# A change to a kernel

A Trainium2 kernel in Tile for eight cores. Each change is traced through the code before it is run; then its result is given, and at the end why.

## The inputs

From the reference program:

~~~python
kernel_name = 'mk_seq_preln_d1_jaxref_r4_7a8758'
~~~

The reference program's inputs, by name, type and shape, before any split over the cores:

~~~text
L0_attn_x_bld: bfloat16 [2, 2048, 256]
L0_attn_Wq: bfloat16 [256, 16, 64]
L0_attn_Wkv_down: bfloat16 [256, 64]
L0_attn_Wk_up: bfloat16 [64, 16, 64]
L0_attn_Wv_up: bfloat16 [64, 16, 64]
L0_attn_Wout: bfloat16 [16, 64, 256]
L0_ffn_router_W: bfloat16 [2, 256, 6]
L0_ffn_router_b: bfloat16 [2, 6]
L0_ffn_gate_bias: bfloat16 [2, 6]
L0_ffn_exp_Wup: bfloat16 [6, 256, 256]
L0_ffn_exp_bup: bfloat16 [6, 256]
L0_ffn_exp_Wg: bfloat16 [6, 256, 256]
L0_ffn_exp_bg: bfloat16 [6, 256]
L0_ffn_exp_Wdown: bfloat16 [6, 256, 256]
L0_ffn_exp_bdown: bfloat16 [6, 256]
L0_ffn_share_Wup: bfloat16 [256, 512]
L0_ffn_share_bup: bfloat16 [512]
L0_ffn_share_Wg: bfloat16 [256, 256]
L0_ffn_share_bg: bfloat16 [256]
L0_ffn_share_Wdown: bfloat16 [256, 256]
L0_ffn_share_bdown: bfloat16 [256]
L0_ffn_norm_w: bfloat16 [2, 256]
~~~

## The kernel

This version passes the check below.

~~~python
import concourse.bass as bass
from concourse import mybir
from concourse.kernels.custom_comms.mesh import tile_mesh_allgather_device
BF = mybir.dt.bfloat16
F = mybir.dt.float32
R = mybir.dt.float32r
H = mybir.dt.float16
AF = mybir.ActivationFunctionType
ALU = mybir.AluOpType
AX = mybir.AxisListType
GROUPS = [list(range(8))]
NE = 6
ET = mybir.EngineType
def input_shard_spec():
    return {"L0_attn_x_bld": ("core_a", None, None)}
def kernel(tc, ins, outs):
    nc = tc.nc
    A = {k.replace("L0_attn_", "").replace("L0_ffn_", ""): v for k, v in ins.items()}
    out = outs[0]
    x = A["x_bld"]
    pid = nc.partition_id()
    jj = pid % 4
    with (
        tc.manual_schedule(engines={ET.PE, ET.Activation, ET.DVE, ET.Pool}),
        tc.sbuf_pool(name="w", bufs=1) as W,
        tc.sbuf_pool(name="wk", bufs=2) as wk,
        tc.sbuf_pool(name="sm", bufs=4) as sm,
        tc.psum_pool(name="ps_f", bufs=2) as ps_f,
    ):
        with (
            tc.sbuf_pool(name="ap", bufs=1) as AP,
            tc.sbuf_pool(name="pp", bufs=4) as ppool,
            tc.psum_pool(name="ps_s", bufs=2) as ps_s,
            tc.psum_pool(name="ps_o", bufs=2) as ps_o,
        ):
            xT = AP.tile([128, 2, 2048], BF, name="xT")
            xt = AP.tile([128, 16, 256], BF, name="xt")
            xtv = x.rearrange("b (k p) d -> b p k d", p=128)
            wqT = AP.tile([128, 8, 256], BF, name="wqT")
            wkv = AP.tile([128, 2, 64], BF, name="wkv")
            wku = AP.tile([64, 1024], BF, name="wku")
            xo = W.tile([128, 4, 256], BF, name="xo")
            xv = x.rearrange("b (t i f) d -> b i t f d", i=128, f=4)
            def load_rows(c):
                nc.sync.dma_start(out=xt[:, 4 * c:4 * c + 4, :], in_=xtv[0, :, 4 * c:4 * c + 4, :])
            def load_cols(c):
                nc.scalar.dma_start_transpose(out=xT[:, :, 512 * c:512 * c + 512], in_=x[0, 512 * c:512 * c + 512, :])
            load_rows(0)
            load_cols(0)
            nc.sync.dma_start(out=wkv[:], in_=A["Wkv_down"].rearrange("(k p) c -> p k c", p=128))
            nc.scalar.dma_start_transpose(out=wqT[:], in_=A["Wq"].rearrange("d h c -> d (h c)"))
            nc.sync.dma_start(out=wku[:], in_=A["Wk_up"].rearrange("c h k -> c (h k)"))
            nc.sync.dma_start(out=xo[:], in_=xv[0, :, :, bass.ds(jj, 1), :].rearrange("i t f d -> i t (f d)"))
            load_rows(1)
            for c in range(1, 4):
                load_cols(c)
            wvu = AP.tile([64, 1024], BF, name="wvu")
            nc.sync.dma_start(out=wvu[:], in_=A["Wv_up"].rearrange("c h k -> c (h k)"))
            wo = AP.tile([128, 8, 256], BF, name="wo")
            nc.sync.dma_start(out=wo[:], in_=A["Wout"].rearrange("(m a) k o -> (a k) m o", a=2))
            load_rows(2)
            load_rows(3)
            wgb = AP.tile([128, 14, 256], BF, name="wgb")
            nc.sync.dma_start(out=wgb[:, 12:14, :], in_=A["share_Wg"].rearrange("(k p) i -> p k i", p=128))
            wupT = AP.tile([128, 2, 1536], BF, name="wupT")
            supT = AP.tile([128, 4, 256], BF, name="supT")
            nc.sync.dma_start_transpose(out=supT[:], in_=A["share_Wup"][:, :])
            ewu = A["exp_Wup"].rearrange("e h i -> (e h) i")
            for c in range(3):
                nc.sync.dma_start(out=wgb[:, 4 * c:4 * c + 4, :], in_=A["exp_Wg"][2 * c:2 * c + 2, :, :].rearrange("e (k p) i -> p (e k) i", p=128))
                nc.sync.dma_start_transpose(out=wupT[:, :, 512 * c:512 * c + 512], in_=ewu[512 * c:512 * c + 512, :])
            rw = AP.tile([128, 2, 2, 6], BF, name="rw")
            nc.sync.dma_start(out=rw[:], in_=A["router_W"].rearrange("j (k p) e -> p j k e", p=128))
            bias_r = AP.tile([30, 128], BF, name="bias_r")
            nc.sync.dma_start(out=bias_r[0:12, :], in_=A["exp_bup"].rearrange("e (f p) -> (e f) p", p=128))
            nc.sync.dma_start(out=bias_r[12:24, :], in_=A["exp_bg"].rearrange("e (f p) -> (e f) p", p=128))
            nc.sync.dma_start(out=bias_r[24:28, :], in_=A["share_bup"].rearrange("(f p) -> f p", p=128))
            nc.sync.dma_start(out=bias_r[28:30, :], in_=A["share_bg"].rearrange("(f p) -> f p", p=128))
            bd = AP.tile([7, 256], BF, name="bd")
            nc.sync.dma_start(out=bd[0:6, :], in_=A["exp_bdown"][:, :])
            nc.sync.dma_start(out=bd[6:7, :], in_=A["share_bdown"].rearrange("(a o) -> a o", a=1))
            rb_b = W.tile([128, 12], BF, name="rb_b")
            nc.sync.dma_start(out=rb_b[:], in_=A["router_b"].rearrange("(a j) e -> a (j e)", a=1).to_broadcast([128, 12]))
            gb_b = W.tile([128, 12], BF, name="gb_b")
            nc.sync.dma_start(out=gb_b[:], in_=A["gate_bias"].rearrange("(a j) e -> a (j e)", a=1).to_broadcast([128, 12]))
            nw = W.tile([128, 512], BF, name="nw")
            nc.sync.dma_start(out=nw[:], in_=A["norm_w"].rearrange("(a j) e -> a (j e)", a=1).to_broadcast([128, 512]))
            wup = W.tile([128, 12, 256], R, name="wup")
            sup = W.tile([128, 2, 512], R, name="sup")
            wgm = W.tile([128, 16, 256], R, name="wgm")
            wd = W.tile([128, 14, 256], R, name="wd")
            def load_ffn(n):
                if n == 0:
                    nc.gpsimd.dma_start(out=sup[:], in_=A["share_Wup"].rearrange("(k p) i -> p k i", p=128))
                elif n == 4:
                    nc.gpsimd.dma_start(out=wd[:, 12:14, :], in_=A["share_Wdown"].rearrange("(k p) i -> p k i", p=128))
                else:
                    dst, nm, e0 = (wup, "exp_Wup", 2 * n - 2) if n < 4 else (wd, "exp_Wdown", 2 * n - 10)
                    nc.gpsimd.dma_start(out=dst[:, 2 * e0:2 * e0 + 4, :], in_=A[nm][e0:e0 + 2, :, :].rearrange("e (k p) i -> p (e k) i", p=128))
            idf = W.tile([128, 128], F, name="idf")
            nc.gpsimd.memset(idf[:], 0.0)
            nc.gpsimd.affine_select(out=idf[:], in_=idf[:], compare_op=ALU.not_equal, fill=1.0, base=0, pattern=[[-1, 128]], channel_multiplier=1)
            idb = AP.tile([128, 128], BF, name="idb")
            idh = W.tile([128, 128], H, name="idh")
            onesm = AP.tile([128, 128], BF, name="onesm")
            nc.vector.memset(onesm[:], 1.0 / 256)
            mhalf = W.tile([128, 4], F, name="mhalf")
            nc.vector.memset(mhalf[:], -0.5)
            bk = AP.tile([128, 8, 128], BF, name="bk")
            nc.vector.memset(bk[:], 0.0)
            nc.vector.tensor_copy(idb[:], idf[:])
            nc.vector.tensor_copy(idh[:], idf[:])
            lat1 = AP.tile([128, 16, 66], BF, name="lat1")
            nc.gpsimd.memset(lat1[:, :, 64:66], 1.0)
            tri = AP.tile([128, 32, 4], BF, name="tri")
            nc.gpsimd.memset(tri[:], 1.0)
            nc.gpsimd.affine_select(out=tri[:].rearrange("p u f -> p (u f)"), in_=tri[:].rearrange("p u f -> p (u f)"), compare_op=ALU.is_ge, fill=0.0, base=0, pattern=[[1, 128]], channel_multiplier=-1)
            mask = AP.tile([128, 32], BF, name="mask")
            nc.gpsimd.tensor_copy(mask[:], tri[:, :, bass.ds(jj, 1)].rearrange("p u f -> p (u f)"))
            pdiag = {}
            for r in (1, 2, 3):
                for k in range(2):
                    pdiag[r, k] = AP.tile([128, 2, 4, 128], BF, name=f"pd{r}_{k}")
            bv = AP.tile([128, 8, 128], BF, name="bv")
            def ff(shape, dt=F):
                return ps_f.tile(shape, dt, tag="ff", name="ff")
            def rsqrt(dst, src, mul, eps, n):
                ve = sm.tile([128, 4], F, tag="ve", name="ve")
                nc.vector.tensor_scalar(ve[:, 0:n], src, mul, eps, op0=ALU.mult, op1=ALU.add)
                nc.gpsimd.tensor_tensor(dst, ve[:, 0:n], mhalf[:, 0:n], op=ALU.pow)
            def stats(mv, src):
                st = sm.tile([128, 6], F, tag="st", name="st")
                nc.vector.bn_stats(st[:], src)
                nc.vector.bn_aggr(mv, st[:])
            qT = AP.tile([128, 4, 8, 128], H, name="qT")
            latT = AP.tile([128, 16, 128], H, name="latT")
            M = AP.tile([128, 2, 8, 128], H, name="M")
            wkc = AP.tile([128, 2, 2, 64], H, name="wkc")
            N = W.tile([128, 8, 256], H, name="N")
            mvo = sm.tile([128, 4, 2], F, tag="mvo", bufs=1, name="mvo")
            rso = sm.tile([128, 4], F, tag="rso", bufs=1, name="rso")
            early = [True]
            def copy2(dst, src):
                (nc.scalar.copy if early[0] else nc.vector.tensor_copy)(dst, src)
            def keys(c):
                mv = sm.tile([128, 4, 2], F, tag="mvk", name="mv")
                rs = sm.tile([128, 4], F, tag="rsk", name="rs")
                for i in range(4):
                    stats(mv[:, i, :], xt[:, 4 * c + i, :])
                    if i == 1:
                        yield
                rsqrt(rs[:], mv[:, :, 1], 1.0, 1e-5, 4)
                yield
                pl = ff([128, 4, 128])
                for i in range(4):
                    kt = 4 * c + i
                    for k in range(2):
                        nc.tensor.matmul(pl[:, i, :], xT[:, k, 128 * kt:128 * kt + 128], wkc[:, k, :, :].rearrange("p d c -> p (d c)"), start=(k == 0), stop=(k == 1))
                yield
                ld = wk.tile([128, 4, 128], H, tag="ld", name="ld")
                nc.vector.tensor_tensor(ld[:], pl[:], rs[:].unsqueeze(2).to_broadcast([128, 4, 128]), op=ALU.mult)
                nc.gpsimd.tensor_copy(lat1[:, 4 * c:4 * c + 4, 0:64], ld[:, :, 0:64])
                yield
                pt = ff([128, 4, 128], H)
                for i in range(4):
                    nc.tensor.transpose(pt[:, i, :], ld[:, i, :], idh[:])
                yield
                copy2(latT[:, 4 * c:4 * c + 4, :], pt[:])
            def q_block(t):
                xn = wk.tile([128, 256], H, tag="xn", name="xn")
                nc.vector.tensor_scalar(xn[:], xo[:, t, :], mvo[:, t, 0:1], rso[:, t:t + 1], op0=ALU.subtract, op1=ALU.mult)
                yield
                pt = ff([128, 2, 128], H)
                for k in range(2):
                    nc.tensor.transpose(pt[:, k, :], xn[:, 128 * k:128 * k + 128], idh[:])
                yield
                xnT = wk.tile([128, 2, 128], H, tag="xnT", name="xnT")
                copy2(xnT[:], pt[:])
                yield
                for q in range(2):
                    pq = ff([128, 4, 128])
                    for m in range(4):
                        for k in range(2):
                            nc.tensor.matmul(pq[:, m, :], M[:, k, 4 * q + m, :], xnT[:, k, :], start=(k == 0), stop=(k == 1))
                    yield
                    (nc.vector.tensor_copy if q == 0 else copy2)(qT[:, t, 4 * q:4 * q + 4, :], pq[:])
            def prep_out():
                nc.gpsimd.memset(bv[:], 0.0)
                pv = ff([128, 8, 64], BF)
                for m in range(8):
                    nc.tensor.transpose(pv[:, m, :], wvu[:, 128 * m:128 * m + 128], idb[0:64, 0:64])
                yield
                nc.vector.tensor_copy(bv[0:64, :, 0:64], pv[0:64, :, :])
                nc.vector.tensor_copy(bv[64:128, :, 64:128], pv[64:128, :, :])
                yield
                for q in range(4):
                    pn = ff([128, 2, 256])
                    for m in range(2):
                        nc.tensor.matmul(pn[:, m, :], bv[:, 2 * q + m, :], wo[:, 2 * q + m, :], start=True, stop=True)
                    yield
                    nc.vector.tensor_copy(N[:, 2 * q:2 * q + 2, :], pn[:])
            rwf = W.tile([128, 2, 2, 6], F, name="rwf")
            biasb = AP.tile([128, 30], BF, name="biasb")
            bias = W.tile([128, 30], F, name="bias")
            bgm = W.tile([128, 8, 2], F, name="bgm")
            bdr = W.tile([7, 256], H, name="bdr")
            iota = W.tile([128, 8], F, name="iota")
            def gblk(u):
                return 2 * u if u < 6 else 12
            def bup_col(u):
                return 2 * u if u < 6 else 24 + 2 * (u - 6)
            def prep_ffn():
                nc.vector.tensor_copy(rwf[:], rw[:])
                nc.gpsimd.iota(iota[:], pattern=[[1, 8]], base=0, channel_multiplier=0, allow_small_or_imprecise_dtypes=True)
                pb = ff([128, 30], BF)
                nc.tensor.transpose(pb[:], bias_r[:], idb[0:30, 0:30])
                nc.vector.tensor_copy(bdr[:], bd[:])
                yield
                nc.vector.tensor_copy(biasb[:], pb[:])
                nc.vector.tensor_copy(bias[:], biasb[:])
                yield
                pm = ff([128, 8, 2])
                for u in range(8):
                    for f in range(2):
                        for k in range(2):
                            c = bup_col(u) + k
                            nc.tensor.matmul(pm[:, u, f:f + 1], wgb[:, gblk(u) + k, 128 * f:128 * f + 128], biasb[:, c:c + 1], start=(k == 0), stop=(k == 1))
                    if u == 3:
                        yield
                yield
                nc.vector.tensor_tensor(bgm[:, 0:6, :], pm[:, 0:6, :], bias[:, 12:24].rearrange("p (u f) -> p u f", f=2), op=ALU.add)
                nc.vector.tensor_tensor(bgm[:, 6:8, :], pm[:, 6:8, :], bias[:, 28:30].unsqueeze(1).to_broadcast([128, 2, 2]), op=ALU.add)
            def merge():
                for u in [6, 7, 0, 1, 2, 3, 4, 5]:
                    pm = ff([128, 2, 256])
                    for hb in range(2):
                        for k in range(2):
                            lhs = wupT[:, k, 256 * u + 128 * hb:256 * u + 128 * hb + 128] if u < 6 else supT[:, 2 * (u - 6) + k, 128 * hb:128 * hb + 128]
                            nc.tensor.matmul(pm[:, hb, :], lhs, wgb[:, gblk(u) + k, :], start=(k == 0), stop=(k == 1))
                        yield
                    nc.vector.tensor_copy(wgm[:, 2 * u:2 * u + 2, :], pm[:])
            x2 = W.tile([128, 4, 256], F, name="x2")
            xf = W.tile([128, 4, 256], F, name="xf")
            xTf = [W.tile([128, 2, 256], F, name=f"xTf{X}") for X in range(2)]
            xTr = [W.tile([128, 2, 256], R, name=f"xTr{X}") for X in range(2)]
            OT = [W.tile([128, 8, 128], H, name=f"OT{i}") for i in range(2)]
            def turn(t):
                X, tb = divmod(t, 2)
                pt = ff([128, 2, 128])
                for k in range(2):
                    nc.tensor.transpose(pt[:, k, :], xf[:, t, 128 * k:128 * k + 128], idf[:])
                yield
                nc.vector.tensor_copy(xTf[X][:, :, 128 * tb:128 * tb + 128], pt[:])
                nc.gpsimd.tensor_copy(xTr[X][:, :, 128 * tb:128 * tb + 128], xTf[X][:, :, 128 * tb:128 * tb + 128])
            steps = []
            for t in range(4):
                order = [4 * t + r for r in range(4)] + list(range(4 * t))
                for g in range(2):
                    for n, kt in enumerate(order):
                        steps.append((t, g, kt, n == 0, n == len(order) - 1))
            S_of, P_of, O_of = {}, {}, {}
            def scores(i):
                t, g, kt, _, _ = steps[i]
                r = max(kt - 4 * t, 0)
                S = ps_s.tile([128, 2, 512], F, tag="S", name="S")
                for b in range(2):
                    nc.tensor.matmul(S[:, b, 0:4 * (128 - 32 * r)], latT[64 * b:64 * b + 64, kt, :], qT[64 * b:64 * b + 64, t, 4 * g:4 * g + 4, 32 * r:128], start=True, stop=True)
                S_of[i] = S
            def expo(i):
                t, g, kt, _, _ = steps[i]
                r = max(kt - 4 * t, 0)
                w = 128 - 32 * r
                S = S_of.pop(i)
                P = pdiag[r, g] if r else ppool.tile([128, 2, 4, 128], BF, tag="P", name="P")
                nc.scalar.activation(P[:, :, :, 32 * r:128], S[:, :, 0:4 * w].rearrange("p b (i q) -> p b i q", q=w), AF.Exp)
                if kt >= 4 * t:
                    strip = P[:].rearrange("p b i q -> p (b i) q")[:, :, 32 * r:32 * r + 32]
                    nc.vector.tensor_tensor(strip, strip, mask[:].unsqueeze(1).to_broadcast([128, 8, 32]), op=ALU.mult)
                P_of[i] = P
            def values(i):
                t, g, kt, first, last = steps[i]
                P = P_of.pop(i)
                for b in range(2):
                    if first:
                        O_of[b] = ps_o.tile([128, 4, 65], F, tag="O", name="O")
                    O = O_of[b]
                    for h in range(4):
                        nc.tensor.matmul(O[:, h, :], P[:, b, h, :], lat1[:, kt, 0:65], start=(first and h == 0), stop=last, skip_group_check=True)
            def epilogue(t, g):
                On = wk.tile([128, 4, 2, 64], H, tag="On", name="On")
                for b in range(2):
                    O = O_of[b]
                    rd = sm.tile([128, 4], F, tag="rd", name="rd")
                    nc.vector.reciprocal(rd[:], O[:, :, 64])
                    nc.vector.tensor_tensor(On[:, :, b, :], O[:, :, 0:64], rd[:].unsqueeze(2).to_broadcast([128, 4, 64]), op=ALU.mult)
                yield
                pt = ff([128, 4, 128], H)
                for i in range(4):
                    nc.tensor.transpose(pt[:, i, :], On[:, i, :, :].rearrange("p b c -> p (b c)"), idh[:])
                yield
                nc.vector.tensor_copy(OT[t % 2][:, 4 * g:4 * g + 4, :], pt[:])
                if g == 0:
                    return
                yield
                pj = ff([128, 256])
                for m in range(8):
                    nc.tensor.matmul(pj[:], OT[t % 2][:, m, :], N[:, m, :], start=(m == 0), stop=(m == 7))
                    if m == 3:
                        yield
                yield
                nc.vector.tensor_tensor(x2[:, t, :], pj[:], xo[:, t, :], op=ALU.add)
                mv = sm.tile([128, 2], F, tag="mvf", name="mv")
                rs = sm.tile([128, 1], F, tag="rsf", name="rs")
                stats(mv[:], x2[:, t, :])
                rsqrt(rs[:], mv[:, 1:2], 1.0, 1e-5, 1)
                yield
                yield
                nc.vector.tensor_scalar(xf[:, t, :], x2[:, t, :], mv[:, 0:1], rs[:, 0:1], op0=ALU.subtract, op1=ALU.mult)
                yield
                yield from turn(t)
            w_of = {}
            def gates(j, X):
                pg = ff([128, 2, 6])
                for tb in range(2):
                    for k in range(2):
                        nc.tensor.matmul(pg[:, tb, :], xTf[X][:, k, 128 * tb:128 * tb + 128], rwf[:, j, k, :], start=(k == 0), stop=(k == 1))
                yield
                gt = sm.tile([128, 2, 6], F, tag="gt", name="gt")
                nc.vector.tensor_tensor(gt[:], pg[:], rb_b[:, 6 * j:6 * j + 6].unsqueeze(1).to_broadcast([128, 2, 6]), op=ALU.add)
                bi = sm.tile([128, 2, 8], F, tag="bi", name="bi")
                nc.vector.memset(bi[:], -3.0e38)
                nc.vector.tensor_tensor(bi[:, :, 0:6], gt[:], gb_b[:, 6 * j:6 * j + 6].unsqueeze(1).to_broadcast([128, 2, 6]), op=ALU.add)
                mx = sm.tile([128, 2, 8], F, tag="mx", name="mx")
                ix = sm.tile([128, 2, 8], mybir.dt.uint32, tag="ix", name="ix")
                for tb in range(2):
                    nc.vector.max(mx[:, tb, :], bi[:, tb, :])
                    nc.vector.max_index(ix[:, tb, :], mx[:, tb, :], bi[:, tb, :])
                yield
                ixf = sm.tile([128, 2, 2], F, tag="ixf", name="ixf")
                nc.vector.tensor_copy(ixf[:], ix[:, :, 0:2])
                sel = sm.tile([128, 2, 2, 6], F, tag="sel", name="sel")
                nc.vector.tensor_tensor(sel[:], iota[:, 0:6].unsqueeze(1).unsqueeze(1).to_broadcast([128, 2, 2, 6]), ixf[:].unsqueeze(3).to_broadcast([128, 2, 2, 6]), op=ALU.is_equal)
                on = sm.tile([128, 2, 6], F, tag="on", name="on")
                nc.vector.tensor_tensor(on[:], sel[:, :, 0, :], sel[:, :, 1, :], op=ALU.add)
                sg = sm.tile([128, 2, 6], F, tag="sg", name="sg")
                nc.vector.tensor_tensor(sg[:], gt[:], on[:], op=ALU.mult)
                G = sm.tile([128, 2], F, tag="G", name="G")
                nc.vector.tensor_reduce(G[:], sg[:], axis=AX.X, op=ALU.add)
                df = sm.tile([128, 2, 6], F, tag="df", name="df")
                nc.vector.scalar_tensor_tensor(df[:], G[:].unsqueeze(2).to_broadcast([128, 2, 6]), -0.5, gt[:], op0=ALU.mult, op1=ALU.add)
                yield
                th = sm.tile([128, 2, 6], F, tag="th", name="th")
                nc.scalar.activation(th[:], df[:], AF.Tanh)
                yield
                nc.vector.tensor_scalar(th[:], th[:], 0.5, 0.5, op0=ALU.mult, op1=ALU.add)
                w8 = sm.tile([128, 2, 8], F, tag="w8", name="w8")
                nc.vector.memset(w8[:, :, 6:8], 2.0)
                nc.vector.tensor_tensor(w8[:, :, 0:6], th[:], on[:], op=ALU.mult)
                yield
                pw = ff([8, 256])
                for tb in range(2):
                    nc.tensor.transpose(pw[:, 128 * tb:128 * tb + 128], w8[:, tb, :], idf[:])
                yield
                wT = sm.tile([8, 256], H, tag="wT", name="wT")
                nc.vector.tensor_copy(wT[:], pw[:])
                wb = wk.tile([128, 6, 256], H, tag="wb", name="wb")
                for e in range(6):
                    nc.sync.dma_start(out=wb[:, e, :], in_=wT[e:e + 1, :].unsqueeze(1).to_broadcast([1, 128, 256]))
                w_of[j, X] = (wT, wb)
            def run(*gens):
                gens = list(gens)
                while gens:
                    for g in list(gens):
                        if next(g, gens) is gens:
                            gens.remove(g)
            def start_keys():
                cm = ff([128, 64])
                for k in range(2):
                    nc.tensor.matmul(cm[:], onesm[:], wkv[:, k, :], start=(k == 0), stop=(k == 1))
                yield
                for k in range(2):
                    for d in range(2):
                        nc.vector.tensor_tensor(wkc[:, k, d, :], wkv[:, k, :], cm[:], op=ALU.subtract)
            def start_q():
                pk = ff([128, 8, 64], BF)
                for m in range(8):
                    nc.tensor.transpose(pk[:, m, :], wku[:, 128 * m:128 * m + 128], idb[0:64, 0:64])
                yield
                nc.vector.tensor_copy(bk[0:64, :, 0:64], pk[0:64, :, :])
                nc.scalar.copy(bk[64:128, :, 64:128], pk[64:128, :, :])
                yield
                for k in range(2):
                    for q in range(2):
                        pm = ff([128, 4, 128])
                        for m in range(4):
                            nc.tensor.matmul(pm[:, m, :], wqT[:, 4 * q + m, 128 * k:128 * k + 128], bk[:, 4 * q + m, :], start=True, stop=True)
                        yield
                        if q == 0:
                            nc.vector.tensor_scalar(M[:, k, 0:4, :], pm[:], 0.125, None, op0=ALU.mult)
                        else:
                            nc.scalar.mul(M[:, k, 4:8, :], pm[:], 0.125)
            def start_own():
                for t in range(4):
                    stats(mvo[:, t, :], xo[:, t, :])
                    if t == 0:
                        rsqrt(rso[:, 0:1], mvo[:, 0:1, 1], 1.0, 1e-5, 1)
                        yield
            kg = keys(0)
            next(kg)
            next(kg)
            run(start_keys())
            sq = start_q()
            next(sq)
            next(kg)
            next(sq)
            stats(mvo[:, 0, :], xo[:, 0, :])
            rsqrt(rso[:, 0:1], mvo[:, 0:1, 1], 1.0, 1e-5, 1)
            next(kg)
            qg = q_block(0)
            next(sq)
            next(qg)
            run(sq, kg, qg)
            for t in range(1, 4):
                stats(mvo[:, t, :], xo[:, t, :])
            rsqrt(rso[:, 1:4], mvo[:, 1:4, 1], 1.0, 1e-5, 3)
            early[0] = False
            for r in (1, 2, 3):
                for k in range(2):
                    nc.gpsimd.memset(pdiag[r, k][:, :, :, 0:32 * r], 0.0)
            live = []
            starts = {0: [lambda: keys(1), lambda: q_block(1)], 4: [prep_out], 8: [lambda: keys(2)], 10: [lambda: q_block(2)],
                      14: [lambda: keys(3)], 16: [lambda: q_block(3)], 22: [prep_ffn], 26: [merge], 50: [lambda: gates(0, 0)]}
            def advance():
                for g in list(live):
                    if next(g, live) is live:
                        live.remove(g)
            scores(0)
            for i, (t, g, kt, first, last) in enumerate(steps):
                expo(i)
                if i + 1 < len(steps):
                    scores(i + 1)
                if i > 0:
                    values(i - 1)
                    if steps[i - 1][4]:
                        live.insert(0, epilogue(*steps[i - 1][0:2]))
                for f in starts.get(i, []):
                    live.append(f())
                advance()
                if 4 <= i and i % 4 == 0 and i // 4 <= 8:
                    load_ffn(i // 4 - 1)
            values(len(steps) - 1)
            live.insert(0, epilogue(3, 1))
            advance()
        with (
            tc.sbuf_pool(name="wf", bufs=2, reuse_waits="tile") as wf,
            tc.psum_pool(name="ps_h", bufs=4, reuse_waits="tile") as ps_h,
            tc.psum_pool(name="ps_g", bufs=2, reuse_waits="tile") as ps_g,
        ):
            aw_of = {0: [], 1: []}
            def new_aw():
                return wf.tile([128, 2, 256], R, tag="aw", bufs=14, name="aw")
            def unit(j, X, u):
                gp = ps_g.tile([128, 2, 256], F, tag="g", name="gp")
                hp = ps_h.tile([128, 2, 256], F, tag="h", name="hp")
                for f in range(2):
                    for k in range(2):
                        nc.tensor.matmul(gp[:, f, :], wgm[:, 2 * u + k, 128 * f:128 * f + 128], xTr[X][:, k, :], start=(k == 0), stop=(k == 1))
                for f in range(2):
                    for k in range(2):
                        up = wup[:, 2 * u + k, 128 * f:128 * f + 128] if u < 6 else sup[:, k, 256 * (u - 6) + 128 * f:256 * (u - 6) + 128 * f + 128]
                        nc.tensor.matmul(hp[:, f, :], up, xTr[X][:, k, :], start=(k == 0), stop=(k == 1))
                s = wf.tile([128, 2, 256], F, tag="s", bufs=3, name="s")
                a = wf.tile([128, 2, 256], F, tag="a", bufs=8, name="a")
                bu = bup_col(u)
                for f in range(2):
                    nc.scalar.activation(s[:, f, :], gp[:, f, :], AF.Silu, bias=bgm[:, u, f:f + 1])
                    nc.vector.scalar_tensor_tensor(a[:, f, :], hp[:, f, :], bias[:, bu + f:bu + f + 1], s[:, f, :], op0=ALU.add, op1=ALU.mult)
                return a
            def up(j, X):
                aws = aw_of[X] = []
                held = []
                def weigh(all_of_them):
                    while held and (all_of_them or (j, X) in w_of):
                        e, a = held.pop(0)
                        aw = new_aw()
                        nc.gpsimd.tensor_tensor(aw[:], a[:], w_of[j, X][1][:, e, :].unsqueeze(1).to_broadcast([128, 2, 256]), op=ALU.mult)
                        aws.append(aw)
                for n, u in enumerate([6, 7, 0, 1, 2, 3, 4, 5]):
                    a = unit(j, X, u)
                    if n == 0:
                        a0 = a
                    elif n == 1:
                        aw = new_aw()
                        nc.gpsimd.tensor_tensor(aw[:], a0[:], a[:], op=ALU.add)
                        aws.append(aw)
                    else:
                        held.append((u, a))
                    weigh(n == 7)
                    yield
            def down(j, X, tb):
                wT = w_of[j, X][0]
                t = 2 * X + tb
                c = slice(128 * tb, 128 * tb + 128)
                pd = ps_h.tile([128, 256], F, tag="h", name="pd")
                nc.tensor.matmul(pd[:], wT[0:7, c], bdr[:], start=True, stop=False)
                for n, u in enumerate([6, 0, 1, 2, 3, 4, 5]):
                    for f in range(2):
                        nc.tensor.matmul(pd[:], aw_of[X][n][:, f, c], wd[:, 2 * u + f, :], start=False, stop=(n == 6 and f == 1))
                y = wf.tile([128, 256], F, tag="y", name="y")
                nc.vector.tensor_tensor(y[:], pd[:], xf[:, t, :], op=ALU.add)
                sq = wf.tile([128, 256], F, tag="sq", name="sq")
                ss = sm.tile([128, 1], F, tag="ss", name="ss")
                nc.scalar.activation(sq[:], y[:], AF.Square, accum_out=ss[:])
                rs = sm.tile([128, 1], F, tag="rms", name="rs")
                rsqrt(rs[:], ss[:], 1.0 / 256, 1e-6, 1)
                nc.vector.scalar_tensor_tensor(xf[:, t, :], y[:], rs[:], nw[:, 256 * j:256 * j + 256], op0=ALU.mult, op1=ALU.mult)
            def finish(t):
                yo = wf.tile([128, 256], BF, tag="yo", name="yo")
                nc.vector.tensor_tensor(yo[:], x2[:, t, :], xf[:, t, :], op=ALU.add)
                every = wf.tile([128, 8, 256], BF, tag="every", name="every")
                tile_mesh_allgather_device(tc, every[:], yo[:], "R p f -> S p R f", replica_groups=GROUPS)
                ov = out.rearrange("b (t i j) d -> t i b j d", i=128, j=4)
                for b in range(2):
                    nc.sync.dma_start(out=ov[t, :, b], in_=every[:, 4 * b:4 * b + 4, :])
            for n, _ in enumerate(up(0, 0)):
                advance()
                advance()
                if n == 5:
                    run(*live)
                    live[:] = [gates(0, 1)]
            for _ in up(0, 1):
                advance()
                advance()
            down(0, 0, 0)
            down(0, 0, 1)
            run(turn(0))
            down(0, 1, 0)
            run(turn(1))
            down(0, 1, 1)
            live.append(gates(1, 0))
            ug = up(1, 0)
            next(ug)
            run(turn(2))
            advance()
            next(ug)
            run(turn(3))
            for _ in ug:
                advance()
                advance()
            live.append(gates(1, 1))
            for _ in up(1, 1):
                advance()
                advance()
            for t in range(4):
                down(1, t // 2, t % 2)
                finish(t)
~~~

## The check

Each version is built for the chip and then run in the instruction-level simulator with its race detector on. The run must end, and the outputs must be finite and agree with the reference within bounds. A version can fail by a data race, a semaphore race, a deadlock, NaN or inf, wrong values, a read of memory that it has not written, or a refusal by the build. The simulator fills memory that was never written with NaN and refuses most reads of bytes that still belong to an earlier tile. Tile gives a tile its slot at its first write; tiles of one tag take their slots in the order in which the code first writes them, while other ready work may be reordered; a deadlock over slots is found when the kernel is built. The race detector takes semaphore waits and drains, with what follows from them, as order. Queue order serves between TensorE's matmuls and transposes, except in the row-tile case below; on another engine it does not order a compute instruction's write after an earlier compute instruction's read, whatever the distance. It also counts as data races, when nothing orders them, two engines on one PSUM bank and 32-partition quadrant, reads included; two matmuls from different row tiles of one tiling mode into one bank and quadrant; and two Pool instructions in which different Q7 cores both read or both write the same 16 partitions, the cores being counted from each operand's start partition. A wait on an engine's compute instruction covers its earlier compute instructions. Most reads of SBUF or PSUM bytes last written under another tensor's name are refused, padding included.

## Change 1, to the kernel above

~~~diff
--- before.py
+++ after.py
@@ -44,22 +44,22 @@
             def load_rows(c):
                 nc.sync.dma_start(out=xt[:, 4 * c:4 * c + 4, :], in_=xtv[0, :, 4 * c:4 * c + 4, :])
             def load_cols(c):
-                nc.scalar.dma_start_transpose(out=xT[:, :, 512 * c:512 * c + 512], in_=x[0, 512 * c:512 * c + 512, :])
+                nc.sync.dma_start_transpose(out=xT[:, :, 512 * c:512 * c + 512], in_=x[0, 512 * c:512 * c + 512, :])
+            nc.gpsimd.dma_start(out=wkv[:], in_=A["Wkv_down"].rearrange("(k p) c -> p k c", p=128))
+            nc.gpsimd.dma_start(out=wku[:], in_=A["Wk_up"].rearrange("c h k -> c (h k)"))
+            nc.scalar.dma_start_transpose(out=wqT[:], in_=A["Wq"].rearrange("d h c -> d (h c)"))
             load_rows(0)
+            nc.sync.dma_start(out=xo[:], in_=xv[0, :, :, bass.ds(jj, 1), :].rearrange("i t f d -> i t (f d)"))
             load_cols(0)
-            nc.sync.dma_start(out=wkv[:], in_=A["Wkv_down"].rearrange("(k p) c -> p k c", p=128))
-            nc.scalar.dma_start_transpose(out=wqT[:], in_=A["Wq"].rearrange("d h c -> d (h c)"))
-            nc.sync.dma_start(out=wku[:], in_=A["Wk_up"].rearrange("c h k -> c (h k)"))
-            nc.sync.dma_start(out=xo[:], in_=xv[0, :, :, bass.ds(jj, 1), :].rearrange("i t f d -> i t (f d)"))
             load_rows(1)
-            for c in range(1, 4):
-                load_cols(c)
+            load_cols(1)
             wvu = AP.tile([64, 1024], BF, name="wvu")
             nc.sync.dma_start(out=wvu[:], in_=A["Wv_up"].rearrange("c h k -> c (h k)"))
             wo = AP.tile([128, 8, 256], BF, name="wo")
             nc.sync.dma_start(out=wo[:], in_=A["Wout"].rearrange("(m a) k o -> (a k) m o", a=2))
-            load_rows(2)
-            load_rows(3)
+            for c in (2, 3):
+                load_rows(c)
+                load_cols(c)
             wgb = AP.tile([128, 14, 256], BF, name="wgb")
             nc.sync.dma_start(out=wgb[:, 12:14, :], in_=A["share_Wg"].rearrange("(k p) i -> p k i", p=128))
             wupT = AP.tile([128, 2, 1536], BF, name="wupT")
@@ -103,8 +103,10 @@
             idb = AP.tile([128, 128], BF, name="idb")
             idh = W.tile([128, 128], H, name="idh")
             onesm = AP.tile([128, 128], BF, name="onesm")
+            zz = AP.tile([128, 512], BF, name="zz")
+            nc.vector.memset(zz[:], 0.0)
             nc.vector.memset(onesm[:], 1.0 / 256)
-            mhalf = W.tile([128, 4], F, name="mhalf")
+            mhalf = W.tile([128, 8], F, name="mhalf")
             nc.vector.memset(mhalf[:], -0.5)
             bk = AP.tile([128, 8, 128], BF, name="bk")
             nc.vector.memset(bk[:], 0.0)
@@ -122,7 +124,10 @@
                 for k in range(2):
                     pdiag[r, k] = AP.tile([128, 2, 4, 128], BF, name=f"pd{r}_{k}")
             bv = AP.tile([128, 8, 128], BF, name="bv")
+            held_now = [False]
+            holding = {}
             def ff(shape, dt=F):
+                held_now[0] = True
                 return ps_f.tile(shape, dt, tag="ff", name="ff")
             def rsqrt(dst, src, mul, eps, n):
                 ve = sm.tile([128, 4], F, tag="ve", name="ve")
@@ -142,15 +147,21 @@
             early = [True]
             def copy2(dst, src):
                 (nc.scalar.copy if early[0] else nc.vector.tensor_copy)(dst, src)
-            def keys(c):
-                mv = sm.tile([128, 4, 2], F, tag="mvk", name="mv")
-                rs = sm.tile([128, 4], F, tag="rsk", name="rs")
-                for i in range(4):
-                    stats(mv[:, i, :], xt[:, 4 * c + i, :])
-                    if i == 1:
-                        yield
-                rsqrt(rs[:], mv[:, :, 1], 1.0, 1e-5, 4)
-                yield
+            def keys(c, rs=None):
+                if rs is None:
+                    mv = sm.tile([128, 4, 2], F, tag="mvk", name="mv")
+                    rs = sm.tile([128, 4], F, tag="rsk", name="rs")
+                    for i in range(0, 4, 2):
+                        st = [sm.tile([128, 6], F, tag="st", name="st") for _ in range(2)]
+                        for k in range(2):
+                            nc.vector.bn_stats(st[k][:], xt[:, 4 * c + i + k, :])
+                        for k in range(2):
+                            nc.vector.bn_aggr(mv[:, i + k, :], st[k][:])
+                        if i == 0:
+                            yield
+                    rsqrt(rs[:], mv[:, :, 1], 1.0, 1e-5, 4)
+                    rs = rs[:]
+                    yield
                 pl = ff([128, 4, 128])
                 for i in range(4):
                     kt = 4 * c + i
@@ -158,7 +169,7 @@
                         nc.tensor.matmul(pl[:, i, :], xT[:, k, 128 * kt:128 * kt + 128], wkc[:, k, :, :].rearrange("p d c -> p (d c)"), start=(k == 0), stop=(k == 1))
                 yield
                 ld = wk.tile([128, 4, 128], H, tag="ld", name="ld")
-                nc.vector.tensor_tensor(ld[:], pl[:], rs[:].unsqueeze(2).to_broadcast([128, 4, 128]), op=ALU.mult)
+                nc.vector.tensor_tensor(ld[:], pl[:], rs.unsqueeze(2).to_broadcast([128, 4, 128]), op=ALU.mult)
                 nc.gpsimd.tensor_copy(lat1[:, 4 * c:4 * c + 4, 0:64], ld[:, :, 0:64])
                 yield
                 pt = ff([128, 4, 128], H)
@@ -166,9 +177,11 @@
                     nc.tensor.transpose(pt[:, i, :], ld[:, i, :], idh[:])
                 yield
                 copy2(latT[:, 4 * c:4 * c + 4, :], pt[:])
-            def q_block(t):
+            def q_block(t, mean=None, rstd=None):
+                mean = mvo[:, t, 0:1] if mean is None else mean
+                rstd = rso[:, t:t + 1] if rstd is None else rstd
                 xn = wk.tile([128, 256], H, tag="xn", name="xn")
-                nc.vector.tensor_scalar(xn[:], xo[:, t, :], mvo[:, t, 0:1], rso[:, t:t + 1], op0=ALU.subtract, op1=ALU.mult)
+                nc.vector.tensor_scalar(xn[:], xo[:, t, :], mean, rstd, op0=ALU.subtract, op1=ALU.mult)
                 yield
                 pt = ff([128, 2, 128], H)
                 for k in range(2):
@@ -227,6 +240,7 @@
                             nc.tensor.matmul(pm[:, u, f:f + 1], wgb[:, gblk(u) + k, 128 * f:128 * f + 128], biasb[:, c:c + 1], start=(k == 0), stop=(k == 1))
                     if u == 3:
                         yield
+                        held_now[0] = True
                 yield
                 nc.vector.tensor_tensor(bgm[:, 0:6, :], pm[:, 0:6, :], bias[:, 12:24].rearrange("p (u f) -> p u f", f=2), op=ALU.add)
                 nc.vector.tensor_tensor(bgm[:, 6:8, :], pm[:, 6:8, :], bias[:, 28:30].unsqueeze(1).to_broadcast([128, 2, 2]), op=ALU.add)
@@ -238,6 +252,7 @@
                             lhs = wupT[:, k, 256 * u + 128 * hb:256 * u + 128 * hb + 128] if u < 6 else supT[:, 2 * (u - 6) + k, 128 * hb:128 * hb + 128]
                             nc.tensor.matmul(pm[:, hb, :], lhs, wgb[:, gblk(u) + k, :], start=(k == 0), stop=(k == 1))
                         yield
+                        held_now[0] = hb == 0
                     nc.vector.tensor_copy(wgm[:, 2 * u:2 * u + 2, :], pm[:])
             x2 = W.tile([128, 4, 256], F, name="x2")
             xf = W.tile([128, 4, 256], F, name="xf")
@@ -307,6 +322,7 @@
                     nc.tensor.matmul(pj[:], OT[t % 2][:, m, :], N[:, m, :], start=(m == 0), stop=(m == 7))
                     if m == 3:
                         yield
+                        held_now[0] = True
                 yield
                 nc.vector.tensor_tensor(x2[:, t, :], pj[:], xo[:, t, :], op=ALU.add)
                 mv = sm.tile([128, 2], F, tag="mvf", name="mv")
@@ -399,27 +415,44 @@
                             nc.vector.tensor_scalar(M[:, k, 0:4, :], pm[:], 0.125, None, op0=ALU.mult)
                         else:
                             nc.scalar.mul(M[:, k, 4:8, :], pm[:], 0.125)
-            def start_own():
-                for t in range(4):
-                    stats(mvo[:, t, :], xo[:, t, :])
-                    if t == 0:
-                        rsqrt(rso[:, 0:1], mvo[:, 0:1, 1], 1.0, 1e-5, 1)
-                        yield
-            kg = keys(0)
-            next(kg)
-            next(kg)
-            run(start_keys())
+            warm_ps = ps_s.tile([128, 2, 512], F, tag="S", name="S")
+            def warm(n):
+                for _ in range(n):
+                    nc.tensor.matmul(warm_ps[:, 0, :], zz[:, 0:128], zz[:], start=True, stop=True)
+            mv0 = sm.tile([128, 5, 2], F, tag="mv0", bufs=1, name="mv0")
+            rs0 = sm.tile([128, 5], F, tag="rs0", bufs=1, name="rs0")
+            warm(4)
+            st0 = [sm.tile([128, 6], F, tag="st0", bufs=5, name="st") for _ in range(5)]
+            for i in range(4):
+                nc.vector.bn_stats(st0[i][:], xt[:, i, :])
+            sk = start_keys()
+            next(sk)
+            warm(2)
             sq = start_q()
             next(sq)
+            warm(3)
+            next(sq)
+            nc.vector.bn_stats(st0[4][:], xo[:, 0, :])
+            for i in range(5):
+                nc.vector.bn_aggr(mv0[:, i, :], st0[i][:])
+            ve0 = sm.tile([128, 5], F, tag="ve0", bufs=1, name="ve0")
+            nc.vector.tensor_scalar(ve0[:], mv0[:, :, 1], 1.0, 1e-5, op0=ALU.mult, op1=ALU.add)
+            nc.gpsimd.tensor_tensor(rs0[:], ve0[:], mhalf[:, 0:5], op=ALU.pow)
+            next(sk, None)
+            for _ in range(2):
+                next(sq)
+            warm(1)
+            kg = keys(0, rs0[:, 0:4])
             next(kg)
+            qg = q_block(0, mv0[:, 4, 0:1], rs0[:, 4:5])
+            next(qg)
+            next(qg)
             next(sq)
-            stats(mvo[:, 0, :], xo[:, 0, :])
-            rsqrt(rso[:, 0:1], mvo[:, 0:1, 1], 1.0, 1e-5, 1)
             next(kg)
-            qg = q_block(0)
-            next(sq)
             next(qg)
-            run(sq, kg, qg)
+            run(sq)
+            next(kg)
+            run(qg, kg)
             for t in range(1, 4):
                 stats(mvo[:, t, :], xo[:, t, :])
             rsqrt(rso[:, 1:4], mvo[:, 1:4, 1], 1.0, 1e-5, 3)
@@ -430,10 +463,23 @@
             live = []
             starts = {0: [lambda: keys(1), lambda: q_block(1)], 4: [prep_out], 8: [lambda: keys(2)], 10: [lambda: q_block(2)],
                       14: [lambda: keys(3)], 16: [lambda: q_block(3)], 22: [prep_ffn], 26: [merge], 50: [lambda: gates(0, 0)]}
-            def advance():
+            def advance(n=2):
+                done = 0
                 for g in list(live):
+                    if done == n:
+                        break
+                    if not holding.get(id(g)) and sum(holding.values()) >= 2:
+                        continue
+                    held_now[0] = False
+                    done += 1
                     if next(g, live) is live:
                         live.remove(g)
+                        holding.pop(id(g), None)
+                    else:
+                        holding[id(g)] = held_now[0]
+            def flush():
+                while live:
+                    advance()
             scores(0)
             for i, (t, g, kt, first, last) in enumerate(steps):
                 expo(i)
@@ -526,11 +572,11 @@
                 advance()
                 advance()
                 if n == 5:
-                    run(*live)
-                    live[:] = [gates(0, 1)]
+                    flush()
+                    live.append(gates(0, 1))
             for _ in up(0, 1):
                 advance()
-                advance()
+            flush()
             down(0, 0, 0)
             down(0, 0, 1)
             run(turn(0))
@@ -540,17 +586,21 @@
             live.append(gates(1, 0))
             ug = up(1, 0)
             next(ug)
+            advance()
             run(turn(2))
+            next(ug)
             advance()
             next(ug)
+            advance()
             run(turn(3))
+            live.append(gates(1, 1))
             for _ in ug:
                 advance()
-                advance()
-            live.append(gates(1, 1))
             for _ in up(1, 1):
                 advance()
-                advance()
+            flush()
             for t in range(4):
                 down(1, t // 2, t % 2)
-                finish(t)
+                if t:
+                    finish(t - 1)
+            finish(3)
~~~

### Trace

1. The hunks in order, without judgement.
 - Loads: `load_cols` moves to the sync queue; `wkv`, `wku` go to gpsimd; `xo`, `load_cols` and `load_rows` are reordered. Destinations keep their shapes.
 - New `zz` [128,512] BF with a memset; `mhalf` grows from 4 to 8 columns.
 - `held_now`, `holding`: Python flags; `held_now` is set in `ff`.
 - `keys(c, rs=None)` and `q_block(t, mean, rstd)` take optional statistics; `keys` pairs its `st` tiles.
 - Lines `held_now[0] = ...` appear in `prep_ffn`, `merge`, `epilogue`.
 - The startup is rewritten: `warm_ps` (tag S), `mv0`, `rs0`, `st0`, `ve0`, new interleaving of `ff` tiles.
 - `advance(n=2)` moves at most two generators per call and skips a non-holder when two hold; `flush` is new.
 - The tail changes calls of `advance`, `flush` and the order of `down`/`finish`.

2. Loads. Are two crossbar transpose streams in flight, `wqT` on scalar and `xT` on sync? The Trainium skill's DMA page says such streams corrupt each other unless serialized. The framework serializes transposing DMAs across streams and owns the semaphores here, so this closes.

3. `zz`, `mhalf`. `nc.vector.memset(zz[:], 0.0)` precedes `warm(4)`. `mhalf[:, 0:5]` lies inside 8 written columns, and `ve0`, `rs0` are [128,5] in SBUF, legal for Pool. Closed.

4. `warm_ps` takes one of two S slots. Each warm matmul writes 512 fp32, exactly bank 0 of the tile, and nobody reads it. Could it collide with `scores`, which uses 64-row tiles? `scores(0)` waits on `latT`, copied from transposes issued after the last warm, so the warms are covered by that wait. Closed.

5. Startup slots of `ff` (two). PE's order of first writes: cm, pk, pm(0,0), pm(0,1), pl, pt of `q_block`, pm(1,0), pm(1,1), pt of `keys`, pq. At the sixth, pm(0,1) and pl are both held in code order. Is that a cycle? pm(0,1) is released by `nc.scalar.mul(M[:, k, 4:8, :], ...)`, the next ACT instruction after the `bk` copy, which needs nothing from the sixth tile. pl is released by the `ld` multiply on DVE, which needs only `rs0`. pm(1,0) takes the other slot freed so; pm(1,1) follows the `xnT` copy. No cycle.
 Statistics: `rs0` is written before `ld` and `xn` read it, and `wkc` is written by `next(sk, None)` before `pl`. `M[:, 1, 4:8]` is written in `run(sq)` before `run(qg, kg)` issues pq. Closed.

6. The main loop. Generators now advance later, so the question is whether any reader is issued before its writer. Calls needed per generator: `keys` 6 (two statistics calls, pl, ld, pt, copy), `q_block` 6, `prep_out` 7, `epilogue(t,0)` 3, `epilogue(t,1)` 10. Steps 0 to 7 are t=0, and 8 to 23 are t=1. `scores(8)` is issued at i=7, before that step's `advance`.
 - i=0: K1 call 1, Q1 call 1.
 - i=1: K1 2, Q1 2 (holds).
 - i=2: K1 3 (holds), Q1 3.
 - i=3: K1 4, Q1 4 (holds).
 - i=4: epilogue E00 enters at the front, `prep_out` P at the back. E00 1, K1 5 (holds). Two moved; P gets nothing.
 - i=5: K1 and Q1 hold, so E00 is skipped. K1 6 ends, Q1 5 holds. P gets nothing.
 - i=6: E00 2, Q1 6 ends. P gets nothing.
 `latT` tiles 4 to 7 and `qT` t=1 are therefore complete before `scores(8)` at i=7. That suspicion closes by one step.

7. `prep_out` against the second epilogue, continuing:
 - i=7: E00 3 ends; P 1 (pv).
 - i=8: `steps[7][4]` is true, E01 is inserted at the front. E01 1, P 2 (`bv` copies).
 - i=9: E01 2 (pt), P 3 (pn for q=0).
 - i=10: E01 3 (`OT` copy), P 4: `nc.vector.tensor_copy(N[:, 2 * q:2 * q + 2, :], pn[:])` writes N[:, 0:2], then pn for q=1.
 - i=11: E01 is first and does not hold; P alone holds, so the sum is 1 and E01 moves. Its call 4 issues `nc.tensor.matmul(pj[:], OT[t % 2][:, m, :], N[:, m, :], ...)` for m=0,1,2,3 and yields at `if m == 3`. Only afterwards does P 5 write N[:, 2:4].
 - i=12: E01 5 issues m=4 to 7; P 6 then writes N[:, 4:6].
 - i=13: P 7 writes N[:, 6:8].

8. Does something else write N[:, 2:8] earlier, or make the matmul wait? `N = W.tile([128, 8, 256], H, name="N")` has one writer, the copy in `prep_out`; no memset touches it. Dependencies follow code order: a read traced before the write gets no wait on it, and the later copy instead waits for the read. PE and DVE are in the `manual_schedule` set, and a reorder could not turn a read-then-write pair into write-then-read in any case. At the version before, every generator moved each step: P made calls 1 to 7 at i=4 to 10, and E01 read N first at i=11, so all of N was ready by one step. The cap of two per call removes three of P's early turns (i=4, 5, 6).

9. Effect: m=2 and m=3 read 256 half-precision columns each that were never written, on all 128 partitions; m=4 to 7 likewise. Memory never written is NaN, so `pj` for t=0 would be NaN and pass to `x2`, `xf` and the outputs if the read itself were let through. The bytes are in a `bufs=1` tile of the outermost pool W, so this is unwritten memory of the tile itself.

10. Remaining places. `flush` empties `live` before `down(0, 0, 0)`, which needs `w_of[0,1]` from `gates(0, 1)`. With the last `flush`, `finish(t - 1)` follows `down` of t-1. These only reorder complete pieces.

11. Weighing. The transposes, the warm matmuls and the startup slots close. The early read of N is fixed by Python issue order and occurs on every schedule, in the t=0 output projection, ahead of anything in the tail. The forecast is a read of never-written SBUF in `epilogue(0, 1)`, whose visible form would be NaN if the read itself were let through.

Verdict before the run: it reads memory that it has not written, or goes out of bounds (chance of passing: 4 in 100).

### Result

The version read memory that it had not written, or went out of bounds.

~~~text
concourse.bass_interp.WorkerFailure: Worker process crashed during simulation: 1 (exit code 1), 2 (exit code 1), 3 (exit code 1), 4 (exit code 1), 5 (exit code 1), 6 (exit code 1), 7 (exit code 1), 8 (exit code 1)
Worker 1 raised RuntimeError: Attempt to read data for sbuf tensor N_215 (id: 48) accessed memory that's uninitialized
(The other workers' errors are in this exception's `raised`, and on stderr.)
~~~

## Trying a fix

Step 7 found it: N_215 is N, whose columns 2 onward `pj` reads at i=11, before P 5. The same cap leaves q_block(2) at call 4 by i=22, so `scores(24)` would read unwritten `qT`. One flush before each new t's scores supplies both and keeps the cap.

~~~diff
--- before.py
+++ after.py
@@ -485,4 +485,6 @@
                 expo(i)
                 if i + 1 < len(steps):
+                    if steps[i + 1][0] != t:
+                        flush()
                     scores(i + 1)
                 if i > 0:
~~~

At i=7 the flush ends `prep_out` before `epilogue(0, 1)` exists. q_block(2) then ends at i=20; keys(3), q_block(3) and `prep_ffn` end in the flush at i=23, and `merge` at i=42. Each epilogue gets its first call in its own step, since at most one generator holds a tile then. `flush` obeys the two-slot rule. What remains is a fault in the startup or tail that the early stop hid. Chance of passing: 84 in 100.

The patched version passed the check.

The run confirms that the patched version passes; it was not run on a chip. The flush cures both reads, but orders more than they need: at i=23 it also puts keys(3), q_block(3) and `prep_ffn` ahead of `scores(24)`, giving up their spread over later steps. Waiting for just the awaited generators would do. "`pj` reads at i=11" holds for m=2 and 3; m=4 to 7 come at i=12. No run tested the `qT` part alone.

## Why change 1 failed

The check and its message give the rule: most reads of memory that was never written are refused, a matmul's read of `N` here among them. As step 8 says, dependencies follow code order, so a copy traced after its reader gives the reader no wait. Before the change every live generator moved at each step, which kept both `N` and `qT` ahead of their readers. The same rule decides `qT` for t=2. A chip would multiply by whatever bytes SBUF held there; the code's order settles that, but not which values come out (not run).

The trace in hindsight. The forecast was right. Step 7 decided it; its turns, i=7 to 13, recount correctly, as does step 8's i=4 to 10 for the version before the change.

Step 10 is false in "`down(0, 0, 0)`, which needs `w_of[0,1]`": the code's `w_of[j, X][0]` gives `w_of[0, 0]` there.

Step 6 tests `scores(8)` and stops, so the trace did not name the second fault, at `scores(24)` (not run alone). In the patched version q_block(2) ends at i=20, before that read.

The result settles step 8's doubt about another writer of `N`.

To carry over. When a change limits how many Python generators advance per step, count each producer's calls against each consumer's, for every later reader and not just the first, since a tile read before its write in traced order gets no wait.
